# A change to a kernel

A Trainium2 kernel in raw Bass. Each change is traced through the code before it is run; then its result is given, and at the end why.

## The inputs

From the reference program:

~~~python
kernel_name = 'mk_xattn_seq_d4_seqx_r8_5f1086'
~~~

The reference program's inputs, by name, type and shape:

~~~text
x: float32 [32, 64, 256]
ctx_2048: float32 [32, 64, 256]
mask_BxS2_bf1: bool [32, 64]
L0_xattn_ln1_w: float32 [256]
L0_xattn_ln1_b: float32 [256]
L0_xattn_ln2_w: float32 [256]
L0_xattn_ln2_b: float32 [256]
L0_xattn_maa_x: float32 [256]
L0_xattn_maa_w1: float32 [256, 160]
L0_xattn_maa_w2: float32 [5, 32, 256]
L0_xattn_maa_stack: float32 [5, 256]
L0_xattn_time_decay: float32 [256]
L0_xattn_decay_w1: float32 [256, 64]
L0_xattn_decay_w2: float32 [64, 256]
L0_xattn_faaaa: float32 [32, 8]
L0_xattn_Wr: float32 [256, 256]
L0_xattn_Wk: float32 [256, 256]
L0_xattn_Wv: float32 [256, 256]
L0_xattn_Wg: float32 [256, 256]
L0_xattn_Wo: float32 [256, 256]
L0_xattn_gn_w: float32 [256]
L0_xattn_gn_b: float32 [256]
L0_xattn_ffn_maa_k: float32 [256]
L0_xattn_ffn_maa_r: float32 [256]
L0_xattn_ffn_Wk: float32 [256, 256]
L0_xattn_ffn_Wr: float32 [256, 256]
L0_xattn_ffn_Wv: float32 [256, 256]
L1_xattn_Wq: float32 [256, 256]
L1_xattn_Wk: float32 [256, 256]
L1_xattn_Wv: float32 [256, 256]
L1_xattn_Wo: float32 [256, 256]
L1_xattn_ln_gamma: float32 [256]
L1_xattn_ln_beta: float32 [256]
L1_xattn_gate: float32 [1]
L2_xattn_Wn: float32 [64, 64]
L2_xattn_bn: float32 [64]
L2_xattn_Wm: float32 [64, 64]
L2_xattn_bm: float32 [64]
L2_xattn_Wl: float32 [64, 64]
L2_xattn_bl: float32 [64]
L2_xattn_Wo: float32 [64, 64]
L2_xattn_bo: float32 [64]
L3_xattn_ln1_scale: float32 [256]
L3_xattn_ln1_offset: float32 [256]
L3_xattn_wq1: float32 [256, 2048]
L3_xattn_bq1: float32 [2048]
L3_xattn_wk1: float32 [256, 2048]
L3_xattn_bk1: float32 [2048]
L3_xattn_wv1: float32 [256, 2048]
L3_xattn_bv1: float32 [2048]
L3_xattn_wo1: float32 [2048, 256]
L3_xattn_bo1: float32 [256]
L3_xattn_bias_k1: float32 [1, 1, 16, 128]
L3_xattn_bias_v1: float32 [1, 1, 16, 128]
L3_xattn_ln2_scale: float32 [256]
L3_xattn_ln2_offset: float32 [256]
L3_xattn_wq2: float32 [256, 2048]
L3_xattn_bq2: float32 [2048]
L3_xattn_wk2: float32 [256, 2048]
L3_xattn_bk2: float32 [2048]
L3_xattn_wv2: float32 [256, 2048]
L3_xattn_bv2: float32 [2048]
L3_xattn_wo2: float32 [2048, 256]
L3_xattn_bo2: float32 [256]
L3_xattn_bias_k2: float32 [1, 1, 16, 128]
L3_xattn_bias_v2: float32 [1, 1, 16, 128]
L3_xattn_ln_mlp_scale: float32 [256]
L3_xattn_ln_mlp_offset: float32 [256]
L3_xattn_w_fc1: float32 [256, 1024]
L3_xattn_b_fc1: float32 [1024]
L3_xattn_w_fc2: float32 [1024, 256]
L3_xattn_b_fc2: float32 [256]
~~~

## The kernel

This version passes the check below. Parts that the changes do not touch are left out, as marked.

~~~python
from contextlib import ExitStack
import numpy as np
import concourse.bass as bass
from concourse import mybir
F32 = mybir.dt.float32
F32R = mybir.dt.float32r
U8 = mybir.dt.uint8
ACT = mybir.ActivationFunctionType
ALU = mybir.AluOpType
AX = mybir.AxisListType.X
P = 128
B, L, E = 32, 64, 256
C = E // P
NT = B * L // P
GB = 8
GT = GB * L
GJ = GT // P
GROUPS = B // GB
MB = 4
MT = MB * L
MJ = MT // P
TURNS = B // MB
S = 8
MIX = 5
MK, MW, MV, MR, MG = range(MIX)
LORA, DLORA = 32, 64
# ... lines 27 to 31 left out
FT = F3 // P
WP = 2 * 3 * C * K3 + 2 * E
EPS = 1e-5
BANK = 512
VECS = ["ln1_w", "ln1_b", "ln2_w", "ln2_b", "maa_x", "stack0", "stack1", "stack2", "stack3", "stack4",
# ... lines 37 to 39 left out
NV = 2 * len(VECS)
# ... lines 41 to 44 left out
NCOL = GATE0 + 1
STEPS_A = ["in", "x", "lora", "lora out", "project", "r", "g"] + [f"recur {d}" for d in range(S)] \
    + ["collect", "bonus", "mean", "var", "out", "ffn in", "shift", "ffn k", "ffn v"]
STEPS_B = ["in", "x2", "kv", "q", "scores 0", "scores 1", "softmax 0", "softmax 1", "turn 0", "turn 1", "heads 0",
           "heads 1", "out", "mix", "norm2", "mn", "scores2 0", "scores2 1", "softmax2 0", "turn2 0", "softmax2 1", "mix2 0", "turn2 1", "mix2 1", "end"]
TAKE = {
# ... lines 51 to 55 left out
ORDER = {engine: [(p, (STEPS_A if p == "a" else STEPS_B)[take[:i].count(p)]) for i, p in enumerate(take)]
         for engine, take in TAKE.items()}
SQ = ["Wr", "Wk", "Wv", "Wg", "Wo", "fWk", "fWr", "fWv", "aWq", "aWk", "aWv", "aWo"]
class Steps:
    def __init__(self, semaphore, names):
        self.sem, self.names, self.next = semaphore, names, 0
    def one(self, name):
        assert self.names[self.next % len(self.names)] == name, (name, self.names[self.next % len(self.names)])
        self.next += 1
        return 1
    def at(self, turn, name):
        return turn * len(self.names) + self.names.index(name) + 1
def program(nc, x, ctx, mask, cols, sq, maa_w1, maa_w2, dec_w1, dec_w2, sel, blocks, w2l, rows3,
# ... lines 69 to 74 left out
    with ExitStack() as whole:
        def alloc(stack):
            return lambda name, shape, dt=F32: stack.enter_context(nc.sbuf_tensor(name, shape, dt))
        def sem(name):
            return whole.enter_context(nc.semaphore(name))
        keep = alloc(whole)
        ps = whole.enter_context(nc.psum_tensor("ps", [P, 8, BANK], F32))
# ... lines 82 to 88 left out
        xres_mv = keep("xres_mv", [P, NT, 2])
        wraw = keep("wraw", [P, WP])
        vrow = keep("vrow", [P, 2, 2 * K3])
        def vec(name, c):
            return col[:, V0[name] + c:V0[name] + c + 1]
        mixers(nc, whole, alloc, sem, ps, locals())
        attention_mlp(nc, whole, alloc, sem, ps, locals())
def mixers(nc, whole, alloc, sem, ps, k):
    xres, xres_mv, ctx_hi, ctx_lo, col, eye, eps, vec = (
        k[n] for n in ("xres", "xres_mv", "ctx_hi", "ctx_lo", "col", "eye", "eps", "vec"))
    with ExitStack() as stack:
# ... lines 100 to 161 left out
        ROWS = 4 * C * MB
# ... lines 163 to 166 left out
        def seq(ap):
            return ap.rearrange("p (b l) -> p b l", b=MB)
        def seq2(ap):
            return ap.rearrange("p c (b l) -> p c b l", b=MB)
        def placed(ap):
            return ap.rearrange("p (r s l) -> p r s l", r=2, s=2)
        def by_batch(ap):
            return ap.rearrange("p (s r l) -> p r s l", r=2, s=2)
        def chan(bank):
            return ps[:, bank, :].rearrange("p (c t) -> p c t", c=C)
        def tok(bank):
            return ps[:, bank, :].rearrange("p (j e) -> p j e", e=E)
# ... lines 179 to 182 left out
        SQ_A = 8
        HALVES = range(C)
        D = range(S)
        SPREAD = [0, 1]
        MIX_G = 3
        PA = Steps(sem("tensor_a_steps"), ["ctx", "x", "lora in"] + [f"lora out {i}" for i in range(MIX)]
                   + ["decay in", "k", "v", "r", "decay out", "g"]
                   + [x for d in D for x in ([f"spread {d}"] + ([f"collect {d - 1}"] if d else []))] + [f"collect {S - 1}"]
                   + ["bonus", "mean", "var", "out", "x1", "ffn k", "ffn r", "ffn v"])
        AA = Steps(sem("scalar_a_steps"), ["sd", "ctxT", "xs", "th", "dl", "kT", "vT", "v hi", "rT", "decay e", "wsh", "gate tanh",
                                           "sq", "gn sd", "sd 1", "xs 1", "relu", "kk", "ffn tanh"])
        VA = Steps(sem("vector_a_steps"), ["xn", "prev", "z"] + [f"mixp {i}" for i in range(MIX)] + ["mix", "gate"]
                   + [x for d in D for x in (f"kv {d}", f"scan {d}")]
                   + ["ruk", "bonus v", "att", "cen", "y", "x1", "mv 1", "xn 1", "prev 1", "xr", "x2"])
        GA = Steps(sem("gpsimd_a_steps"), [f"mix {i}" for i in range(MIX_G)] + ["v lo", "first 0"]
                   + [x for d in D for x in ([f"first {d + 1}"] if d + 1 < S else []) + [f"read {d}"]] + ["ctx hi", "ctx lo"])
        VS = Steps(sem("vector_stat_steps"), ["mv a"])
        PB = Steps(sem("tensor_b_steps"), ["a", "x2", "k", "v", "q", "scores 0", "scores 1", "probs 0", "probs 1", "heads", "out", "mm", "ml", "mn"]
                   + [f"s2 {j}" for j in range(MJ)] + [x for j in range(MJ) for x in (f"p2 {j}", f"mo {j}")] + ["out 2"])
        AB = Steps(sem("scalar_b_steps"), ["sd", "aT", "x2T", "ke", "v1", "q", "exp 0", "exp 1", "probsT 0", "probsT 1", "oT", "mmT", "mlT", "sd 2",
                                           "mnT"] + [f"exp2 {j}" for j in range(MJ)] + [f"p2T {j}" for j in range(MJ)] + ["moT"])
        VB = Steps(sem("vector_b_steps"), ["mv", "cn", "less 0", "less 1", "probs 0", "probs 1", "x3", "mv 2", "xn 2"]
                   + [f"neg2 {j}" for j in range(MJ)] + [f"p2 {j}" for j in range(MJ)] + ["x4"])
        GB_ = Steps(sem("gpsimd_b_steps"), ["mask"])
        block = stack.enter_context(nc.Block())
        def weave(eng, name, part_a, part_b):
            def turn(g, with_a, with_b):
                a, b = part_a(g) if with_a else None, part_b(g - 1) if with_b else None
                a_next, b_next = next(a) if with_a else None, next(b) if with_b else None
                for part, step in ORDER[name]:
                    if part == "a" and step == a_next:
                        a_next = next(a, None)
                    if part == "b" and step == b_next:
                        b_next = next(b, None)
                assert a_next is None and b_next is None, (a_next, b_next)
            turn(0, True, False)
            with eng.Fori(1, TURNS) as g:
# ... lines 220 to 222 left out
        def _(sp):
            def constants(signal, *copies):
                for dst, src in copies:
                    sp.dma_start(dst, src).then_inc(signal, 16)
            def load_a(g, first=False):
                if not first:
                    sp.wait_ge(VA.sem, VA.at(g - 1, "x1"))
                sp.dma_start(xin[:], k["xt"][:, bass.ds(g * MJ, MJ), :]).then_inc(x_in, 16)
                sp.dma_start(cin[:], k["ct"][:, bass.ds(g * MJ, MJ), :]).then_inc(c_in, 16)
            def load_b(g, first=False):
                if not first:
                    sp.wait_ge(PB.sem, PB.at(g - 1, "ml"))
                    sp.wait_ge(GB_.sem, GB_.at(g - 1, "mask"))
                sp.dma_start(cinb[:], k["ct"][:, bass.ds(g * MJ, MJ), :]).then_inc(cb_in, 16)
                for o in range(2):
                    sp.dma_start(masku[o * L:(o + 1) * L], k["mask_pairs"][bass.ds(g * MJ, MJ), o].partition_broadcast(L)).then_inc(m_in, 16)
# ... lines 239 to 247 left out
            with sp.Fori(1, TURNS) as g:
                load_a(g)
                load_b(g)
            sp.dma_start(k["wraw"][:], k["w3"][0]).then_inc(w3_in, 16)
            sp.dma_start(k["vrow"][:], k["vrows"][0].partition_broadcast(P)).then_inc(w3_in, 16)
            sp.wait_ge(w3_in, 48)
        @block.tensor
        def _(pe):
            def mm(out, lhsT, rhs, start=True, stop=True, **kw):
                return pe.matmul(out, lhsT, rhs, start=start, stop=stop, **kw)
            def turn_tiles(bank, src):
                for c in HALVES:
                    for j in range(MJ):
                        last = pe.transpose(chan(bank)[:, c, j * P:(j + 1) * P], src[:, j, c * P:(c + 1) * P], eye[:])
                return last
            def to_channels(bank, w, src):
                for m in HALVES:
                    for c in HALVES:
                        last = mm(chan(bank)[:, m, :], w[:, c, m * P:(m + 1) * P], src[:, c, :], c == 0, c == C - 1)
                return last
            def to_tokens(bank, w, src):
                for j in range(MJ):
                    for c in HALVES:
                        last = mm(tok(bank)[:, j, :], src[:, c, j * P:(j + 1) * P], w[:, c, :], c == 0, c == C - 1)
                return last
            W = {n: wsq[:, i] for i, n in enumerate(SQ)}
            def collect(g, d):
                pe.wait_ge(GA.sem, GA.at(g, f"read {d}"))
                for c in HALVES:
                    last = mm(chan(3)[:, c, :], sel[:, 1, d, :], pr[:, d % 2, c, :], d == 0 and c == 0, d == S - 1,
                              skip_group_check=True)
                last.then_inc(PA.sem, PA.one(f"collect {d}"))
            def keep_warm(n, bank=3):
                for _ in range(n):
                    mm(ps[:, bank, :], eye[:], wsq[:, 0:1].rearrange("p n c e -> p (n c e)"))
            def part_a(g):
# ... lines 284 to 299 left out
                for i in range(MIX):
                    if i >= 3:
                        pe.wait_ge(VA.sem, VA.at(g, f"mixp {i - 3}"))
                    at, part = (32 * i, 0) if i < 4 else (0, 1)
                    for c in HALVES:
                        last = mm(chan(i % 3)[:, c, :], w2m[at:at + LORA, part, c * P:(c + 1) * P], th[at:at + LORA, part, :])
# ... lines 306 to 372 left out
            def part_b(g):
# ... lines 374 to 392 left out
                for i in range(2):
# ... lines 394 to 397 left out
                    for c in HALVES:
                        for b in range(MB):
                            for r in (2 * i, 2 * i + 1):
                                rows, o, at = slice(32 * r, 32 * r + 32), L * (b % 2), (c * MJ + b // 2) * P
                                last = mm(ps[o:o + L, 4 + r, at:at + P], q1T[rows, c, b * L:(b + 1) * L],
                                          ke[rows, c, b].rearrange("p e l -> p (e l)"))
# ... lines 404 to 438 left out
                for j in range(MJ):
# ... lines 440 to 442 left out
                    for o in range(2):
                        rows = slice(o * L, (o + 1) * L)
                        for h in range(2):
                            last = mm(ps[:, 4 + 2 * j + o, h * E:(h + 1) * E], mnT[rows, j, h * P:(h + 1) * P], mmT[rows, j, :])
# ... lines 447 to 473 left out
        def _(act):
            def affine_turned(bank, w, b):
                for c in HALVES:
                    last = act.activation(xs[:, c, :, 1:], seq(chan(bank)[:, c, :]), ACT.Identity, bias=vec(b, c), scale=vec(w, c))
                return last
# ... lines 479 to 530 left out
            def part_b(g):
# ... lines 532 to 549 left out
                for e in range(2):
                    half = slice(e * L, (e + 1) * L)
                    last = act.copy(v1[half].rearrange("p b (h e d) -> p (b h) e d", e=2, d=D1)[:, :, e, :],
                                    ps[half, 6, :].rearrange("p (n d) -> p n d", d=D1))
# ... lines 554 to 601 left out
        def _(ve):
            p3 = probs[:].rearrange("p r (n l) -> p (r n) l", l=L)
            mask_row = mbias[:].rearrange("p j e l -> p (j e l)").unsqueeze(1)
            def over(numbers):
                return numbers.unsqueeze(2).broadcast_to([P, ROWS // 2, L])
            def stats(stat, mean_var, src):
                for j in range(MJ):
                    ve.bn_stats(stat[:, j, :], src[:, j, :])
                ve.drain()
                for j in range(MJ):
                    last = ve.bn_aggr(mean_var[:, j, :], stat[:, j, :])
                return last
            def normalise(dst, src, mean_var, dev, inv):
                ve.reciprocal(inv, dev)
                ve.drain()
                for j in range(MJ):
                    last = ve.tensor_scalar(dst[:, j, :], src[:, j, :], mean_var[:, j, 0:1], inv[:, j:j + 1],
                                            ALU.subtract, ALU.mult)
                return last
            def shift(g, row, prev, producer):
                ve.tensor_copy(xs[:, :, :, 0:1], seq2(ctxT[:])[:, :, :, row:row + 1]).then_inc(VA.sem, VA.one(prev))
                ve.drain()
                ve.wait_ge(AA.sem, AA.at(g, producer))
                ve.tensor_tensor(seq2(sx[:]), xs[:, :, :, 0:L], xs[:, :, :, 1:], ALU.subtract)
                ve.drain()
            def mixed(dst, name):
                for c in HALVES:
                    last = ve.scalar_tensor_tensor(seq(dst[:, c, :]), seq(sx[:, c, :]), vec(name, c), xs[:, c, :, 1:],
                                                   ALU.mult, ALU.add)
                return last
            def part_a(g):
# ... lines 633 to 655 left out
                for d in D:
# ... lines 657 to 662 left out
                    ve.drain()
                    ve.wait_ge(GA.sem, GA.at(g, f"first {d}"))
                    if d >= 2:
                        ve.wait_ge(GA.sem, GA.at(g, f"read {d - 2}"))
# ... lines 667 to 680 left out
                ve.wait_ge(PA.sem, PA.at(g, "mean"))
                ve.tensor_tensor(kT[:], th[:], chan(0), ALU.subtract).then_inc(VA.sem, VA.one("cen"))
                ve.drain()
                for c in HALVES:
# ... lines 685 to 713 left out
            def part_b(g):
# ... lines 715 to 718 left out
                normalise(cn, cinb, mvb[:, 0], sdb[:, 0, :], rsb[:, 0]).then_inc(VB.sem, VB.one("cn"))
                rows = [slice(i * ROWS // 2, (i + 1) * ROWS // 2) for i in range(2)]
                for i in range(2):
                    yield f"scores {i}"
                    ve.wait_ge(PB.sem, PB.at(g, f"scores {i}"))
                    if i == 0:
                        ve.wait_ge(GB_.sem, GB_.at(g, "mask"))
                    two = slice(2 * i, 2 * i + 2)
                    for c in HALVES:
                        ve.scalar_tensor_tensor(probs[:, two, c * MT:(c + 1) * MT], ps[:, 4 + 2 * i:6 + 2 * i, c * MT:(c + 1) * MT],
# ... lines 729 to 731 left out
                    ve.drain()
                    ve.tensor_tensor(p3[:, rows[i]], p3[:, rows[i]], over(red[:, 0, rows[i]]), ALU.subtract)\
                        .then_inc(VB.sem, VB.one(f"less {i}"))
                for i in range(2):
# ... lines 736 to 751 left out
                for j in range(MJ):
                    yield f"scores2 {j}"
                    at = slice(4 * j, 4 * j + 4)
                    ve.wait_ge(PB.sem, PB.at(g, f"s2 {j}"))
                    ve.tensor_reduce(red2[:, 2, at], ps[:, 4 + 2 * j:6 + 2 * j, :].rearrange("p o (h e) -> p (o h) e", e=E), AX, ALU.max)
                    ve.drain()
                    ve.tensor_scalar(red2[:, 0, at], red2[:, 2, at], -1.0, None, ALU.mult).then_inc(VB.sem, VB.one(f"neg2 {j}"))
                for j in range(MJ):
                    yield f"softmax2 {j}"
                    at = slice(4 * j, 4 * j + 4)
                    ve.wait_ge(AB.sem, AB.at(g, f"exp2 {j}"))
                    ve.reciprocal(red2[:, 3, at], red2[:, 1, at])
# ... lines 764 to 787 left out
        def _(gp):
            def first(g, d):
                if d >= 2:
                    gp.wait_ge(VA.sem, VA.at(g, f"scan {d - 2}"))
                    gp.nop(nofuse=True)
                gp.tensor_copy(kv[:, d % 2, :, :, 0:1], s0[:, :, bass.ds(g * MB, MB), d:d + 1]).then_inc(GA.sem, GA.one(f"first {d}"))
            def part_a(g):
                yield "lora out"
                for i in range(MIX_G):
                    gp.wait_ge(VA.sem, VA.at(g, f"mixp {i}"))
                    gp.tensor_tensor(seq2(mix[:, i]), seq2(mix[:, i]), xs[:, :, :, 1:], ALU.add).then_inc(GA.sem, GA.one(f"mix {i}"))
                yield "r"
                gp.wait_ge(AA.sem, AA.at(g, "v hi"))
                gp.tensor_tensor(v_lo[:], vT[:].rearrange("p c t -> p (c t)"), v_hi[:].bitcast(F32), ALU.subtract)\
                    .then_inc(GA.sem, GA.one("v lo"))
                for d in D:
                    yield f"recur {d}"
                    if d == 0:
                        gp.wait_ge(AA.sem, AA.at(g, "rT"))
                        gp.nop(nofuse=True)
                        first(g, 0)
                    if d + 1 < S:
                        first(g, d + 1)
                    gp.wait_ge(VA.sem, VA.at(g, f"scan {d}"))
                    if d >= 2:
                        gp.wait_ge(PA.sem, PA.at(g, f"collect {d - 2}"))
                    gp.tensor_tensor(pr[:, d % 2], rT[:], sc[:, d % 2], ALU.mult).then_inc(GA.sem, GA.one(f"read {d}"))
                yield "bonus"
                gp.wait_ge(AA.sem, AA.at(g, "ctxT"))
                gp.nop(nofuse=True)
                where = bass.ds(g * MT, MT)
                pieces = [(placed(ctx_hi[:, c, where]), placed(ctx_lo[:, c, where]), by_batch(ctxT[:, c, :])) for c in HALVES]
                for hi, lo, source in pieces:
                    last = gp.tensor_copy(hi, source)
                last.then_inc(GA.sem, GA.one("ctx hi"))
                gp.drain()
                for hi, lo, source in pieces:
                    last = gp.tensor_tensor(lo, source, hi.bitcast(F32), ALU.subtract)
                last.then_inc(GA.sem, GA.one("ctx lo"))
            def part_b(g):
                yield "in"
                gp.wait_ge(m_in, g * 32 + 32)
                gp.nop(nofuse=True)
                gp.tensor_scalar(mbias[:], masku[:].unsqueeze(2).broadcast_to([P, MJ, 2, L]), 1.0, 3e38, ALU.subtract, ALU.mult)
                gp.drain()
                gp.tensor_scalar(mbias[:], mbias[:], 10.0, None, ALU.mult).then_inc(GB_.sem, GB_.one("mask"))
            gp.wait_ge(wa_in, 48)
            gp.tensor_copy(spread[:], sel[:, 0]).then_inc(spread_ready, 1)
            gp.wait_ge(s0_in, 32)
            weave(gp, "gpsimd", part_a, part_b)
def attention_mlp(nc, whole, alloc, sem, ps, k):
    xres, ctx_hi, ctx_lo, col, eye, eps, brow, vec, mv, wraw, vrow = (k[n] for n in (
        "xres", "ctx_hi", "ctx_lo", "col", "eye", "eps", "brow", "vec", "xres_mv", "wraw", "vrow"))
    with ExitStack() as stack:
        sb = alloc(stack)
        h_hi = sb("h_hi", [P, C, B * L], F32R)
        h_lo = sb("h_lo", [P, C, B * L], F32R)
        xn = sb("xn3", [P, NT, E])
        v = sb("v3", [P, 2, GJ, 2 * K3])
        st = sb("st3", [P, NT, 6])
        sd = sb("sd3", [P, NT])
        rs = sb("rs3", [P, NT])
        WQ, WK, WV, WO = 0, 2 * C * K3, 4 * C * K3, 6 * C * K3
        w_hi = sb("w_hi", [P, 2, WP], F32R)
        w_lo = sb("w_lo", [P, 2, WP], F32R)
        vb = sb("vb", [P, 2, 2 * K3])
        qT = sb("qT", [P, 2, GT])
        ge = qT
        kT = sb("k3T", [P, 2, GB, L + 1])
        e = sb("e3", [P, 2 * GJ, L + 1])
        probs = sb("probs3", [P, 2 * GJ, L])
        r3 = sb("r3", [P, 3, 2 * GJ])
        pT = sb("pT", [P, 2, 2, P])
        c_hi = sb("c_hi", [P, 2, GT], F32R)
        c_lo = sb("c_lo", [P, 2, GT], F32R)
        f1raw = xn[:, 0:NT // 2, :].rearrange("p j e -> p (j e)").rearrange("p (c f) -> p c f", c=C)
        f2raw = xn[:, NT // 2:, :]
        f1_hi = sb("f1_hi", [P, C, F3], F32R)
        f1_lo = sb("f1_lo", [P, C, F3], F32R)
        f2_hi = sb("f2_hi", [P, FT, E], F32R)
        f2_lo = sb("f2_lo", [P, FT, E], F32R)
        hb = sb("hb", [P, 2, 4, 2])
        g_hi = ctx_hi[:, 0, 0:2 * GT].rearrange("p (n t) -> p n t", n=2)
        g_lo = ctx_lo[:, 0, 0:2 * GT].rearrange("p (n t) -> p n t", n=2)
        PAIRS = H3 // 2
        ITER = PAIRS // 2
        UNITS = 2 * GROUPS
        ALL = ITER * UNITS
        BA, BB, BS, BC, BO = 0, 1, 2, 4, 6
        SW = 2 * L
        s = {n: sem(n) for n in """stats_made first_hi_made w_loaded w_ready f_loaded f_ready
            q_made q_read k_made k_read v_made v_read scores_made less_made exp_made probs_made
            probs_turned pT_read ctx_made ctx_hi_made ctx_lo_made out_made out_added
            turned sd_made hT_made xn_made split_made
            fc1_made gelu_made gelu_split fc2_made fc2_added stored""".split()}
        HEADS = range(2)
        def tiles(g):
            return slice(g * GJ, (g + 1) * GJ)
        def turned(g):
            return xn[:, tiles(g), :].rearrange("p j e -> p (j e)").rearrange("p (c t) -> p c t", c=C)
        def parts(j):
            return j % UNITS // GROUPS, j % GROUPS
        def upto(t, g):
            return t * GROUPS + g + 1
        def unit(att, i, j):
            return i * UNITS + (att * ALL + j + 1)
        def head(att, i, j, hd):
            return i * 2 * UNITS + (att * 2 * ALL + 2 * j + hd + 1)
        def turns(eng, units):
            units(0, True, False)
            with eng.Fori(1, ITER - 1) as i:
                units(i, False, False)
            units(ITER - 1, False, True)
        def passes(a_hi, a_lo, b_hi, b_lo):
            return ((a_hi, b_hi), (a_hi, b_lo), (a_lo, b_hi))
        def norm_of(att, j, peeled, last):
            if peeled and j + 1 < GROUPS:
                return att, j + 1
            return (att + 1, 0) if last and j == UNITS - 1 else None
        def stats_of(att, j, peeled, last):
            if last and j >= UNITS - 2:
                return att + 1, j - (UNITS - 2)
            return (att, j + 2) if peeled and att and j < 2 else None
        LAST = (1, ITER - 1, UNITS - 1)
        BEFORE = (1, ITER - 1, UNITS - 2)
        block = stack.enter_context(nc.Block())
        @block.sync
        def _(sp):
            def pair(at):
                sp.wait_ge(s["w_ready"], at)
                sp.dma_start(wraw[:], k["w3"][bass.ds(at, 1)]).then_inc(s["w_loaded"], 16)
                sp.dma_start(vrow[:], k["vrows"][bass.ds(at, 1)].partition_broadcast(P)).then_inc(s["w_loaded"], 16)
            with sp.Fori(1, 2 * PAIRS - 1) as n:
                pair(n)
            sp.wait_ge(s["split_made"], upto(1, GROUPS - 1))
            sp.dma_start(f1raw, k["fc1"]).then_inc(s["f_loaded"], 16)
            sp.dma_start(f2raw, k["fc2"]).then_inc(s["f_loaded"], 16)
            pair(2 * PAIRS - 1)
            for g in range(GROUPS):
                sp.wait_ge(s["fc2_added"], g + 1)
                sp.dma_start(k["ot"][:, g * GJ:(g + 1) * GJ, :], xres[:, g * GJ:(g + 1) * GJ, :]).then_inc(s["stored"], 16)
            sp.wait_ge(s["stored"], 16 * GROUPS)
        @block.gpsimd
        def _(gp):
            def pair(att, i, par, first=False):
                n = i * 2 + (att * PAIRS + par)
                if first and par == 0:
                    gp.wait_ge(s["first_hi_made"], 1)
                else:
                    gp.wait_ge(s["w_loaded"], n * 32)
                    if not first:
                        gp.wait_ge(s["out_made"], n * GROUPS - GROUPS)
                    gp.nop(nofuse=True)
                    gp.tensor_copy(w_hi[:, par, :], wraw[:])
                gp.tensor_tensor(vb[:, par, :], vrow[:, 0, :], vrow[:, 1, :], ALU.subtract)
                for m, name in enumerate(("bq", "bk", "bias_k", "bias_v")):
                    gp.tensor_copy(hb[:, par, m, :], col[:, bass.ds(i * 4 + (H0[name, att] + 2 * par), 2)])
                gp.drain()
                gp.tensor_tensor(w_lo[:, par, :], wraw[:], w_hi[:, par, :].bitcast(F32), ALU.subtract)\
                    .then_inc(s["w_ready"], 1)
            for par in range(2):
                pair(0, 0, par, True)
            for att in range(2):
                with gp.Fori(1 - att, ITER) as i:
                    for par in range(2):
                        pair(att, i, par)
            gp.wait_ge(s["f_loaded"], 32)
            gp.tensor_copy(f1_hi[:], f1raw[:])
            gp.tensor_copy(f2_hi[:], f2raw[:])
            gp.drain()
            gp.tensor_tensor(f1_lo[:], f1raw[:], f1_hi[:].bitcast(F32), ALU.subtract)
            gp.tensor_tensor(f2_lo[:], f2raw[:], f2_hi[:].bitcast(F32), ALU.subtract).then_inc(s["f_ready"], 1)
        @block.tensor
        def _(pe):
            def products(out, terms, halves):
                every = [(a(c), b(c)) for c in range(halves) for a, b in terms]
                for n, (a, b) in enumerate(every):
                    last = pe.matmul(out, a, b, start=n == 0, stop=n == len(every) - 1)
                return last
            def norm(t, g, bank=BS):
                pe.wait_ge(s["xn_made"], upto(t, g))
                for c in range(C):
                    for j in range(GJ):
                        last = pe.transpose(ps[:, bank + c, j * P:(j + 1) * P], xn[:, g * GJ + j, c * P:(c + 1) * P], eye[:])
                last.then_inc(s["turned"], 1)
            def turn_probs(att, i, j, bank):
                pe.wait_ge(s["probs_made"], unit(att, i, j))
                for n in range(2 * C):
                    last = pe.transpose(ps[:, bank, n * P:(n + 1) * P], probs[:, 2 * n:2 * n + 2, :], eye[:])
                last.then_inc(s["probs_turned"], 1)
            def heads_out(att, i, j):
                pp, g = parts(j)
                for hd in HEADS:
                    for n in range(GJ):
                        for half in range(2):
                            rows = slice(half * L, (half + 1) * L)
                            for w in range(2):
                                at = hd * K3 + w * L
                                last = pe.matmul(ps[w * L:(w + 1) * L, BC + half, (hd * GJ + n) * L:(hd * GJ + n + 1) * L],
                                                 v[rows, g % 2, n, at:at + L], pT[rows, hd, n // 2, n % 2 * L:(n % 2 + 1) * L],
                                                 start=True, stop=True)
                last.then_inc(s["ctx_made"], 1)
            def project_out(att, i, j, first=False):
                pp, g = parts(j)
                pe.wait_ge(s["ctx_lo_made"], unit(att, i, j))
                if not first:
                    pe.wait_ge(s["out_added"], unit(att, i, j - 1))
                for t in range(GJ):
                    at = (t % 2 * 2 + t // 2) * P
                    for hd in HEADS:
                        for n, (a, b) in enumerate(passes(c_hi, c_lo, w_hi, w_lo)):
                            last = pe.matmul(ps[:, BO + t // 2, (t % 2) * E:(t % 2 + 1) * E], a[:, hd, at:at + P],
                                             b[:, pp, WO + hd * E:WO + (hd + 1) * E], start=hd == 0 and n == 0 and t % 2 == 0,
                                             stop=hd == 1 and n == 2, skip_group_check=True)
                last.then_inc(s["out_made"], 1)
            def attention(att):
                def acts(part, g, width=GT, at=0):
                    return lambda c: part[:, c, g * GT + at:g * GT + at + width]
                def units(i, peeled, last):
                    for j in range(UNITS):
                        pp, g = parts(j)
                        first = peeled and att == 0 and j == 0
                        def weights(part, at, width=K3):
                            return lambda c: part[:, pp, at + c * width:at + (c + 1) * width]
                        def queries(hd):
                            products(ps[:, BA, :], [(weights(a, WQ + hd * C * K3), acts(b, g))
                                                    for a, b in passes(w_hi, w_lo, h_hi, h_lo)], C).then_inc(s["q_made"], 1)
                        def keys(hd):
                            products(ps[:, BB, :], [(weights(a, WK + hd * C * K3), acts(b, g))
                                                    for a, b in passes(w_hi, w_lo, ctx_hi, ctx_lo)], C).then_inc(s["k_made"], 1)
                        def values(half, bank):
                            for t in range(2):
                                done = products(ps[:, bank, t * 2 * K3:(t + 1) * 2 * K3],
                                                [(acts(a, g, P, (2 * half + t) * P), weights(b, WV, 2 * K3))
                                                 for a, b in passes(ctx_hi, ctx_lo, w_hi, w_lo)], C)
                            done.then_inc(s["v_made"], 1)
                        if g == 0:
                            pe.wait_ge(s["w_ready"], i * 2 + (att * PAIRS + pp + 1))
                        if peeled and pp == 0:
                            pe.wait_ge(s["split_made"], upto(att, g))
                        if not first:
                            pe.wait_ge(s["v_read"], head(att, i, j - 1, 1))
                        queries(0)
                        keys(0)
                        pe.wait_ge(s["q_read"], head(att, i, j, 0))
                        queries(1)
                        turn = norm_of(att, j, peeled, last)
                        if not first and turn:
                            pe.wait_ge(s["less_made"], unit(att, i, j - 1))
                        if turn:
                            norm(*turn)
                        pe.wait_ge(s["k_read"], head(att, i, j, 0))
                        keys(1)
                        if not (peeled and att == 0 and j < 2):
                            project_out(att, i, j - 2, peeled and att == 0 and j == 2)
                        pe.wait_ge(s["q_read"], head(att, i, j, 1))
                        if not first:
                            turn_probs(att, i, j - 1, BA)
                        pe.wait_ge(s["k_read"], head(att, i, j, 1))
                        values(0, BB)
                        if not first:
                            pe.wait_ge(s["pT_read"], unit(att, i, j - 1))
                        values(1, BA)
                        if turn:
                            pe.wait_ge(s["hT_made"], upto(*turn))
                        if not first:
                            pe.wait_ge(s["less_made"], unit(att, i, j - 1))
                        for hd in HEADS:
# ... lines 1056 to 1061 left out
                        done.then_inc(s["scores_made"], 1)
                        if not first:
                            heads_out(att, i, j - 1)
                turns(pe, units)
# ... lines 1066 to 1068 left out
            def fc1(m):
                g, f = m // FT, m % FT
                if f == 0:
                    pe.wait_ge(s["split_made"], upto(2, g))
                if m >= 2:
                    pe.wait_ge(s["gelu_made"], m - 1)
                terms = [(lambda c, a=a: a[:, c, f * P:(f + 1) * P], lambda c, b=b: b[:, c, g * GT:(g + 1) * GT])
                         for a, b in passes(f1_hi, f1_lo, h_hi, h_lo)]
                products(ps[:, m % 2, :], terms, C).then_inc(s["fc1_made"], 1)
            def fc2(m):
                g, f = m // FT, m % FT
                bank = 2 + g % 2 * 2
                pe.wait_ge(s["gelu_split"], m + 1)
                if f == 0 and g >= 2:
                    pe.wait_ge(s["fc2_added"], g - 1)
                for t in range(GJ):
                    three = passes(g_hi, g_lo, f2_hi, f2_lo)
                    for o, (a, b) in enumerate(three):
                        last = pe.matmul(ps[:, bank + t // 2, (t % 2) * E:(t % 2 + 1) * E], a[:, m % 2, t * P:(t + 1) * P],
                                         b[:, f, :], start=f == 0 and o == 0 and t % 2 == 0, stop=f == FT - 1 and o == 2,
                                         skip_group_check=True)
                last.then_inc(s["fc2_made"], 1)
            project_out(*BEFORE)
            pe.wait_ge(s["v_read"], head(*LAST, 1))
            pe.wait_ge(s["f_ready"], 1)
            fc1(0)
            turn_probs(*LAST, BB)
# ... lines 1096 to 1119 left out
        def _(act):
            def deviation(t, g):
                if t:
                    act.wait_ge(s["stats_made"], upto(t - 1, g))
                act.activation(sd[:, tiles(g)], mv[:, tiles(g), 1], ACT.Sqrt, bias=eps[:]).then_inc(s["sd_made"], 1)
            def affine(t, g, bank=BS):
                act.wait_ge(s["turned"], upto(t, g))
                for c in range(C):
                    last = act.activation(turned(g)[:, c, :], ps[:, bank + c, :], ACT.Identity,
                                          bias=vec(f"o{t + 1}", c), scale=vec(f"s{t + 1}", c))
                last.then_inc(s["hT_made"], 1)
            def probs_out(att, i, j, bank=BA):
                act.wait_ge(s["probs_turned"], unit(att, i, j))
                act.copy(pT[:].rearrange("p h n q -> p (h n q)"), ps[:, bank, :]).then_inc(s["pT_read"], 1)
            def ctx_out(att, i, j):
                pp, g = parts(j)
                act.wait_ge(s["ctx_made"], unit(att, i, j))
                for hd in HEADS:
                    act.activation(c_hi[:, hd].rearrange("p (a x) -> p a x", a=2), ps[:, BC:BC + 2, hd * GT // 2:(hd + 1) * GT // 2],
                                   ACT.Identity, bias=hb[:, pp, 3, hd:hd + 1]).then_inc(s["ctx_hi_made"], 1)
            def attention(att):
                def units(i, peeled, last):
                    for j in range(UNITS):
                        pp, g = parts(j)
                        first = peeled and att == 0 and j == 0
                        def queries(hd):
                            act.wait_ge(s["q_made"], head(att, i, j, hd))
                            act.activation(qT[:, hd], ps[:, BA, :], ACT.Identity, bias=hb[:, pp, 0, hd:hd + 1])\
                                .then_inc(s["q_read"], 1)
                        def keys(hd):
                            act.wait_ge(s["k_made"], head(att, i, j, hd))
                            if g == 0:
                                act.copy(kT[:, hd, :, L:L + 1], hb[:, pp, 2, hd:hd + 1].unsqueeze(1).broadcast_to([P, GB, 1]))
                            act.activation(kT[:, hd, :, 0:L], ps[:, BB, :].rearrange("p (b l) -> p b l", b=GB), ACT.Identity,
                                           bias=hb[:, pp, 1, hd:hd + 1]).then_inc(s["k_read"], 1)
                        if g == 0:
                            act.wait_ge(s["w_ready"], i * 2 + (att * PAIRS + pp + 1))
                            act.nop(nofuse=True)
                        queries(0)
                        keys(0)
                        queries(1)
                        turn = norm_of(att, j, peeled, last)
                        if turn:
                            affine(*turn)
                        keys(1)
                        if not first:
                            probs_out(att, i, j - 1)
                        due = stats_of(att, j, peeled, last)
                        if due:
                            deviation(*due)
                        if not first:
                            ctx_out(att, i, j - 1)
                        act.wait_ge(s["less_made"], unit(att, i, j))
                        act.activation(e[:], e[:], ACT.Exp, scale=float(K3) ** -0.5).then_inc(s["exp_made"], 1)
                turns(act, units)
            def gelu(m):
                act.wait_ge(s["fc1_made"], m + 1)
                if m >= 2:
                    act.wait_ge(s["gelu_split"], m - 1)
                act.activation(ge[:, m % 2, :], ps[:, m % 2, :], ACT.Gelu, bias=col[:, FC0 + m % FT:FC0 + m % FT + 1])\
                    .then_inc(s["gelu_made"], 1)
            for g in range(GROUPS):
                deviation(0, g)
            act.copy(w_hi[:, 0, :], wraw[:]).then_inc(s["first_hi_made"], 1)
            affine(0, 0)
            for att in range(2):
# ... lines 1186 to 1201 left out
        def _(ve):
            def stats(t, g):
                ve.drain()
                for j in range(g * GJ, (g + 1) * GJ):
                    ve.bn_stats(st[:, j, :], xres[:, j, :])
                ve.drain()
                for j in range(g * GJ, (g + 1) * GJ):
                    last = ve.bn_aggr(mv[:, j, :], st[:, j, :])
                last.then_inc(s["stats_made"], 1)
            def normalise(t, g):
                ve.wait_ge(s["sd_made"], upto(t, g))
                ve.reciprocal(rs[:, tiles(g)], sd[:, tiles(g)])
                ve.drain()
                if t == 2 and g == 0:
                    ve.wait_ge(s["f_ready"], 1)
                for j in range(g * GJ, (g + 1) * GJ):
                    last = ve.tensor_scalar(xn[:, j, :], xres[:, j, :], mv[:, j, 0:1], rs[:, j:j + 1], ALU.subtract, ALU.mult)
                last.then_inc(s["xn_made"], 1)
            def split(t, g):
                ve.wait_ge(s["hT_made"], upto(t, g))
                hi, lo = h_hi[:, :, g * GT:(g + 1) * GT], h_lo[:, :, g * GT:(g + 1) * GT]
                ve.tensor_copy(hi, turned(g))
                ve.drain()
                ve.tensor_tensor(lo, turned(g), hi.bitcast(F32), ALU.subtract).then_inc(s["split_made"], 1)
            def add_bias(t, g):
                ve.tensor_tensor(xres[:, tiles(g), :], xres[:, tiles(g), :], brow[:, t:t + 1, :].broadcast_to([P, GJ, E]), ALU.add)
            def ctx_lo_part(att, i, j):
                pp, g = parts(j)
                ve.wait_ge(s["ctx_hi_made"], head(att, i, j, 1))
                for hd in HEADS:
                    last = ve.scalar_tensor_tensor(c_lo[:, hd].rearrange("p (a x) -> p a x", a=2),
                                                   ps[:, BC:BC + 2, hd * GT // 2:(hd + 1) * GT // 2], hb[:, pp, 3, hd:hd + 1],
                                                   c_hi[:, hd].bitcast(F32).rearrange("p (a x) -> p a x", a=2),
                                                   ALU.add, ALU.subtract)
                last.then_inc(s["ctx_lo_made"], 1)
            def add_out(att, i, j):
                pp, g = parts(j)
                ve.wait_ge(s["out_made"], unit(att, i, j))
                ve.tensor_tensor(xres[:, tiles(g), :], ps[:, BO:BO + 2, :].rearrange("p a (b x) -> p (a b) x", x=E),
                                 xres[:, tiles(g), :], ALU.add).then_inc(s["out_added"], 1)
            def attention(att):
                def units(i, peeled, last):
                    for j in range(UNITS):
                        pp, g = parts(j)
                        first = peeled and att == 0 and j == 0
                        if not (peeled and att == 0 and j < 2):
                            add_out(att, i, j - 2)
                        due = stats_of(att, j, peeled, last)
                        if due:
                            stats(*due)
                        if g == 0:
                            ve.wait_ge(s["w_ready"], i * 2 + (att * PAIRS + pp + 1))
                        for half in range(2):
                            ve.wait_ge(s["v_made"], head(att, i, j, half))
                            ve.tensor_tensor(v[:, g % 2, 2 * half:2 * half + 2],
                                             ps[:, (BB, BA)[half], :].rearrange("p (t x) -> p t x", t=2),
                                             vb[:, pp:pp + 1, :].broadcast_to([P, 2, 2 * K3]), ALU.add).then_inc(s["v_read"], 1)
                        turn = norm_of(att, j, peeled, last)
                        if turn:
                            split(*turn)
                        if due:
                            normalise(*due)
                        elif peeled and att == 0 and j < 2:
                            normalise(0, j + 2)
                        ve.wait_ge(s["scores_made"], unit(att, i, j))
                        scores = ps[:, BS:BS + 2, :].rearrange("p a (b x) -> p (a b) x", x=SW)[:, :, 0:L + 1]
                        ve.tensor_reduce(r3[:, 0, :], scores, AX, ALU.max)
                        ve.drain()
                        ve.tensor_tensor(e[:], scores, r3[:, 0, :].unsqueeze(2).broadcast_to([P, 2 * GJ, L + 1]), ALU.subtract)\
                            .then_inc(s["less_made"], 1)
                        if not first:
                            ctx_lo_part(att, i, j - 1)
                        ve.wait_ge(s["exp_made"], unit(att, i, j))
                        ve.tensor_reduce(r3[:, 1, :], e[:], AX, ALU.add)
                        ve.drain()
                        ve.reciprocal(r3[:, 2, :], r3[:, 1, :])
                        ve.drain()
                        ve.tensor_tensor(probs[:], e[:, :, 0:L], r3[:, 2, :].unsqueeze(2).broadcast_to([P, 2 * GJ, L]), ALU.mult)\
                            .then_inc(s["probs_made"], 1)
                        if peeled and pp:
                            add_bias(att, g)
                turns(ve, units)
            def split_gelu(m):
                ve.wait_ge(s["gelu_made"], m + 1)
                if m >= 2:
                    ve.wait_ge(s["fc2_made"], m - 1)
                ve.tensor_copy(g_hi[:, m % 2, :], ge[:, m % 2, :])
                ve.drain()
                ve.tensor_tensor(g_lo[:, m % 2, :], ge[:, m % 2, :], g_hi[:, m % 2, :].bitcast(F32), ALU.subtract)\
                    .then_inc(s["gelu_split"], 1)
            def add_mlp(g):
                bank = 2 + g % 2 * 2
                ve.wait_ge(s["fc2_made"], (g + 1) * FT)
                ve.tensor_tensor(xres[:, tiles(g), :], ps[:, bank:bank + 2, :].rearrange("p a (b x) -> p (a b) x", x=E),
                                 xres[:, tiles(g), :], ALU.add).then_inc(s["fc2_added"], 1)
            normalise(0, 0)
            normalise(0, 1)
            split(0, 0)
            for att in range(2):
                attention(att)
            add_out(*BEFORE)
            stats(2, 2)
            split_gelu(0)
            ctx_lo_part(*LAST)
            split(2, 1)
            normalise(2, 2)
            split_gelu(1)
            add_out(*LAST)
            stats(2, 3)
            split_gelu(2)
            split(2, 2)
            normalise(2, 3)
            split_gelu(3)
            split_gelu(4)
            split(2, 3)
            for m in range(5, GROUPS * FT):
                split_gelu(m)
                if m - 5 < GROUPS:
                    add_bias(2, m - 5)
                if m % FT == 0:
                    add_mlp(m // FT - 1)
            add_mlp(GROUPS - 1)
def _halves(v):
    return v.reshape(C, P).T
def _kxm(w):
    return w.reshape(-1, P, w.shape[-1]).transpose(1, 0, 2)
def kernel(**a):
    import concourse.bacc as bacc
    from concourse.bass_utils import run_bass_kernel_spmd
    a = {n: np.asarray(v) for n, v in a.items()}
    l0, l1, l2, l3 = ({n[len(p):]: v for n, v in a.items() if n.startswith(p)}
                      for p in ("L0_xattn_", "L1_xattn_", "L2_xattn_", "L3_xattn_"))
    f32 = np.float32
    vectors = {n: l0[n] for n in ("ln1_w", "ln1_b", "ln2_w", "ln2_b", "maa_x", "time_decay", "gn_w", "gn_b",
                                  "ffn_maa_k", "ffn_maa_r")}
    vectors |= {f"stack{i}": l0["maa_stack"][i] for i in range(MIX)}
    vectors |= {"faaaa": l0["faaaa"].reshape(E), "ln_gamma": l1["ln_gamma"], "ln_beta": l1["ln_beta"]}
    vectors |= {"s1": l3["ln1_scale"], "o1": l3["ln1_offset"], "s2": l3["ln2_scale"], "o2": l3["ln2_offset"],
                "s3": l3["ln_mlp_scale"], "o3": l3["ln_mlp_offset"]}
    columns = [_halves(vectors[n]) for n in VECS]
    for at in ("1", "2"):
        columns += [l3[n + at].reshape(H3, K3).T for n in ("bq", "bk", "bias_k", "bias_v")]
    columns.append(l3["b_fc1"].reshape(FT, P).T)
    columns += [np.tile(l2[n], 2).reshape(P, 1) for n in ("bn", "bm", "bl", "bo")]
    even = (np.arange(P) // D1 % 2 == 0).astype(f32)
    columns += [even.reshape(P, 1), 1 - even.reshape(P, 1), np.broadcast_to(l1["gate"].reshape(1, 1), (P, 1))]
    cols = np.concatenate(columns, axis=1)
    square = [l0["Wr"].T, l0["Wk"].T, l0["Wv"].T, l0["Wg"].T, l0["Wo"].T, l0["ffn_Wk"].T, l0["ffn_Wr"].T,
              l0["ffn_Wv"].T, l1["Wq"].T, l1["Wk"].T, l1["Wv"].T, l1["Wo"].T]
    sq = np.stack([_kxm(w) for w in square], axis=1)
    n = np.arange(P)
    head = n[:, None] // S == n[None, :] // S
    spread = np.stack([head & (n[:, None] % S == d) for d in range(S)], axis=1).astype(f32)
    sel = np.stack([spread, spread.transpose(2, 1, 0)], axis=1)
    blocks = np.stack([head.astype(f32), head.astype(f32) / f32(S)], axis=1)
    w2l = np.zeros((P, 4, P), f32)
    for i, name in enumerate(("Wn", "Wm", "Wl", "Wo")):
        for o in (0, L):
            w2l[o:o + L, i, o:o + L] = l2[name].T
    pairs = []
    for at in ("1", "2"):
        qk = [_kxm(l3[w + at]).reshape(P, C, H3 // 2, 2, K3).transpose(2, 0, 3, 1, 4) for w in ("wq", "wk")]
        vv = _kxm(l3["wv" + at]).reshape(P, C, H3 // 2, 2 * K3).transpose(2, 0, 1, 3)
        oo = l3["wo" + at].reshape(H3 // 2, 2, K3, E).transpose(0, 2, 1, 3)
        pairs.append(np.concatenate([t.reshape(H3 // 2, P, -1) for t in (*qk, vv, oo)], axis=2))
    w3 = np.concatenate(pairs)
    vrows = np.concatenate([np.stack([l3[n + at].reshape(H3 // 2, 2 * K3) for n in ("bv", "bias_v")], axis=1)
                            for at in ("1", "2")])
    arrays = {
        "x": a["x"], "ctx": a["ctx_2048"], "mask": a["mask_BxS2_bf1"].view(np.uint8), "cols": cols, "sq": sq,
        "maa_w1": _kxm(l0["maa_w1"]), "maa_w2": l0["maa_w2"].reshape(MIX * LORA, E),
        "dec_w1": _kxm(l0["decay_w1"]), "dec_w2": l0["decay_w2"], "sel": sel, "blocks": blocks, "w2l": w2l,
        "rows3": np.stack([l3["bo1"], l3["bo2"], l3["b_fc2"]]), "w3": w3, "vrows": vrows,
        "fc1": _kxm(l3["w_fc1"]), "fc2": _kxm(l3["w_fc2"]), "ident": np.eye(P, dtype=f32),
    }
    nc = bacc.Bacc("TRN2", target_bir_lowering=False, num_devices=1)
    ins, handles = {}, {}
    for name, v in arrays.items():
        ins[f"in_{name}"] = np.ascontiguousarray(v)
        handles[name] = nc.dram_tensor(f"in_{name}", v.shape, mybir.dt.from_np(v.dtype), kind="ExternalInput").ap()
    handles["out"] = nc.dram_tensor("out_0", (B, L, E), F32, kind="ExternalOutput").ap()
    program(nc, **handles)
    r = run_bass_kernel_spmd(nc, [ins], core_ids=[0])
    return r.results[0]["out_0"]
~~~

## The check

Each version is built for the chip and then run in the instruction-level simulator with its race detector on. The run must end, and the outputs must be finite and agree with the reference within bounds. A version can fail by a data race, a semaphore race, a deadlock, NaN or inf, wrong values, a read of memory that it has not written, or a refusal by the build. The simulator fills memory that was never written with NaN and refuses most reads of bytes that still belong to an earlier tile.

## Change 1, to the kernel above

~~~diff
--- before.py
+++ after.py
@@ -875,7 +875,7 @@
         ALL = ITER * UNITS
         BA, BB, BS, BC, BO = 0, 1, 2, 4, 6
         SW = 2 * L
-        s = {n: sem(n) for n in """stats_made first_hi_made w_loaded w_ready f_loaded f_ready
+        s = {n: sem(n) for n in """stats_made first_hi_made first_lo_made w_loaded w_ready f_loaded f_ready
             q_made q_read k_made k_read v_made v_read scores_made less_made exp_made probs_made
             probs_turned pT_read ctx_made ctx_hi_made ctx_lo_made out_made out_added
             turned sd_made hT_made xn_made split_made
@@ -943,7 +943,10 @@
                 for m, name in enumerate(("bq", "bk", "bias_k", "bias_v")):
                     gp.tensor_copy(hb[:, par, m, :], col[:, bass.ds(i * 4 + (H0[name, att] + 2 * par), 2)])
                 gp.drain()
-                gp.tensor_tensor(w_lo[:, par, :], wraw[:], w_hi[:, par, :].bitcast(F32), ALU.subtract)\
+                rest = slice(WV if first and par == 0 else 0, WP)
+                if first and par == 0:
+                    gp.wait_ge(s["first_lo_made"], 1)
+                gp.tensor_tensor(w_lo[:, par, rest], wraw[:, rest], w_hi[:, par, rest].bitcast(F32), ALU.subtract)\
                     .then_inc(s["w_ready"], 1)
             for par in range(2):
                 pair(0, 0, par, True)
@@ -1295,8 +1298,11 @@
                 ve.tensor_tensor(xres[:, tiles(g), :], ps[:, bank:bank + 2, :].rearrange("p a (b x) -> p (a b) x", x=E),
                                  xres[:, tiles(g), :], ALU.add).then_inc(s["fc2_added"], 1)
             normalise(0, 0)
+            ve.wait_ge(s["first_hi_made"], 1)
+            ve.tensor_tensor(w_lo[:, 0, 0:WV], wraw[:, 0:WV], w_hi[:, 0, 0:WV].bitcast(F32), ALU.subtract)\
+                .then_inc(s["first_lo_made"], 1)
+            split(0, 0)
             normalise(0, 1)
-            split(0, 0)
             for att in range(2):
                 attention(att)
             add_out(*BEFORE)
~~~

### Trace

1. The diff, hunk by hunk.
 - Semaphore list: adds `first_lo_made`.
 - gpsimd `pair`: for `first and par == 0`, the `w_lo[:, par]` subtraction covers `WV:WP` only, after a wait on `first_lo_made >= 1`. Every other call covers `0:WP`.
 - Vector prologue: adds a wait on `first_hi_made`, a subtraction into `w_lo[:, 0, 0:WV]` that increments `first_lo_made`, and moves `split(0, 0)` ahead of `normalise(0, 1)`.

2. Does every column of `w_lo[:, 0]` get written? `WV` is 4\*C\*K3 and `WP` is 6\*C\*K3 + 2E. Vector writes 0 to WV, which holds the query and key weights. GpSimd writes WV to WP, which holds values and output weights. There is no gap or overlap. For par 1 and all loop trips, `first` is False or par is 1, so the slice starts at 0.

3. Are the vector operands legal and ready? `w_lo` and `w_hi` are F32R in SBUF, `wraw` is F32, and all three views are [P, WV]. Vector already writes `c_lo`, also F32R, from F32 and bitcast inputs. All start at partition 0, so the two-SBUF-input quadrant hazard in the Trainium skill's VectorE page does not arise. `w_hi[:, 0]` comes from `act.copy(w_hi[:, 0, :], wraw[:]).then_inc(s["first_hi_made"], 1)`, and the new wait precedes the read. `wraw` holds pair 0 by `sp.wait_ge(w3_in, 48)` at the end of the earlier block, the same source the scalar copy uses.

4. Can the DMA for pair 1 overwrite `wraw` while vector still reads it? `sp` pair(1) does `sp.wait_ge(s["w_ready"], 1)`. The first `w_ready` increment sits on the GpSimd subtraction, which comes after `gp.wait_ge(s["first_lo_made"], 1)`. That value arrives only when the vector instruction completes. Hence vector read, `first_lo_made`, GpSimd subtraction, `w_ready` 1, DMA: ordered.

5. Can TensorE read vector's part of `w_lo` early? At j = 0, g = 0, i = 0, att = 0 it waits for `w_ready >= 1`, and that increment follows `first_lo_made`. The keys and queries are covered by the same chain. The later rewrite of `w_lo[:, 0]` is n = 2: GpSimd waits for `w_loaded >= 64` and `out_made >= 4`, and it had already waited on vector's write. The write-after-write is ordered.

6. Do the counts hold? `first_lo_made` gets one increment and one wait at 1. `first_hi_made` gets one increment, with two waiters at 1. Neither is inside a loop, so no other increment can satisfy them.

7. Could the new waits form a cycle? Vector: `normalise(0, 0)` needs `sd_made` 1. Scalar issues four deviations with t = 0, hence with no wait, then the copy. So `first_hi_made` depends on nothing from vector. Vector then subtracts, and GpSimd's wait opens. GpSimd needs nothing else for par 0, and vector does not wait on GpSimd here.

8. Could moving `split(0, 0)` starve someone? It waits for `hT_made >= 1`, from `affine(0, 0)`, which needs `turned` 1, which needs `xn_made` 1 from `normalise(0, 0)`, still earlier. TensorE's call of norm(0, 0) is in left-out lines 1066 to 1068. The printed `norm_of(0, 0, True, ...)` returns (0, 1), so the second norm is inside unit 0, after `queries(0)`, and that needs `split_made` 1. Its wait `xn_made >= 2` is met by `normalise(0, 1)`, which now follows the split. That normalise waits on `sd_made >= 2`, already issued by scalar. No cycle appears.

9. Same-engine vector hazards: the Trainium skill's VectorE page warns that back-to-back reads after writes need protection. The new subtraction reads `wraw` and `w_hi`, neither written by vector. `split` has its drain between hi and lo. `normalise(0, 1)` has a drain after the reciprocal and touches tiles 4 to 7 of `xn`, while the split reads tiles 0 to 3. In unit 0 vector next writes `v`, which nothing before it touched.

10. GpSimd's own operands: `w_hi[WV:]` is covered by `first_hi_made`, waited at the head of the pair. On this trip `vb` and `hb` are written and drained as before, and `w_ready` still follows them.

11. Forecast: no fault found. The riskiest access is vector's read of `wraw[:, 0:WV]` against the pair 1 DMA, closed by GpSimd's wait on `first_lo_made` ahead of the `w_ready` increment. Since the values computed are unchanged, the run should agree with the reference.

Verdict before the run: it passes the check (chance of passing: 92 in 100).

### Result

The version passed the check. It also gave the right result on a Trainium2 chip.

## Why change 1 passed

A near version failed with a data race:

~~~text
RaceCondition: Single-core race (core 0)
WRITE(wraw) without proper synchronization with prior op READ(wraw) which is DVE instruction #961, but this WRITE is only synchronized with DVE instructions through #955. The current op is SDMA packets on HWDGE queue of SP (qSPDynamicHW) engines 0,1,2,3,4,5,6,7,8,9,10,11,12,13,14,15 (#57 on engine 0).
Prior Instruction I-10713 : DVE TensorTensor wait:S[first_hi_made]>=1 out=[dt.float32r@w_lo_set:[[4096, 128], [1, 1024]]] in=[dt.float32@wraw_set:[[2048, 128], [1, 1024]], dt.float32@w_hi_set:[[4096, 128], [1, 1024]]] op=AluOpType.subtract 
[cut]
~~~

From that version to this one:

~~~diff
--- before.py
+++ after.py
@@ -876,5 +876,5 @@
         BA, BB, BS, BC, BO = 0, 1, 2, 4, 6
         SW = 2 * L
-        s = {n: sem(n) for n in """stats_made first_hi_made w_loaded w_ready f_loaded f_ready
+        s = {n: sem(n) for n in """stats_made first_hi_made first_lo_made w_loaded w_ready f_loaded f_ready
             q_made q_read k_made k_read v_made v_read scores_made less_made exp_made probs_made
             probs_turned pT_read ctx_made ctx_hi_made ctx_lo_made out_made out_added
@@ -945,4 +945,6 @@
                 gp.drain()
                 rest = slice(WV if first and par == 0 else 0, WP)
+                if first and par == 0:
+                    gp.wait_ge(s["first_lo_made"], 1)
                 gp.tensor_tensor(w_lo[:, par, rest], wraw[:, rest], w_hi[:, par, rest].bitcast(F32), ALU.subtract)\
                     .then_inc(s["w_ready"], 1)
@@ -1298,5 +1300,6 @@
             normalise(0, 0)
             ve.wait_ge(s["first_hi_made"], 1)
-            ve.tensor_tensor(w_lo[:, 0, 0:WV], wraw[:, 0:WV], w_hi[:, 0, 0:WV].bitcast(F32), ALU.subtract)
+            ve.tensor_tensor(w_lo[:, 0, 0:WV], wraw[:, 0:WV], w_hi[:, 0, 0:WV].bitcast(F32), ALU.subtract)\
+                .then_inc(s["first_lo_made"], 1)
             split(0, 0)
             normalise(0, 1)
~~~

The split gives `wraw` one more reader, beside the scalar copy and GpSimd. Vector subtracts columns `0:WV`, 1024 by the message, while GpSimd covers `WV:WP`. The next writer of `wraw` is the sync queue's `pair(1)`, which waits only for `w_ready >= 1`, and `w_ready` is incremented by GpSimd's subtraction alone. The rule, from the code and the message, is that this one increment must also stand for vector's read. It does so because vector's instruction carries `.then_inc(s["first_lo_made"], 1)` and GpSimd runs `gp.wait_ge(s["first_lo_made"], 1)` before the subtraction that increments `w_ready`.

The near version differs only in lacking that semaphore, its increment and its wait. Its message names the pair: the DMA write of `wraw` against DVE #961, the TensorTensor that waits on `first_hi_made` and covers 1024 columns. The write was ordered only through DVE #955. The same chain also puts vector's part of `w_lo` before TensorE's `w_ready` wait; no message shows that pair. Before the change GpSimd did the whole subtraction itself, so `w_ready` covered every read of `wraw` that formed `w_lo`, and the scalar copy was covered by GpSimd's wait on `first_hi_made`.

The trace in hindsight. The forecast was right. Step 4 decided it: vector read, `first_lo_made`, GpSimd subtraction, `w_ready` 1, then the DMA, which is exactly the order the near version lacked. Step 5 carried the same chain to TensorE; its values recount as `w_loaded` 64 and `out_made` 4 for n = 2. Step 8 rested partly on left-out lines for the first `norm(0, 0)`; the passing run settles that the moved `split(0, 0)` does not deadlock in the simulator, and the chip run gave the right result.

To carry over. When part of one engine's read of a DMA-refilled buffer moves to a second engine, check that the semaphore the refill waits on is incremented only after the second engine's read has completed, and that consumers waiting on the same semaphore also see the second engine's writes.
